# A change to a kernel

A Trainium2 kernel in raw Bass. Each change is traced through the code before it is run; then its result is given, and at the end why.

## The inputs

From the reference program:

~~~python
kernel_name = 'mk_cond_resid_d2_seqx_r2_552d44'
~~~

The reference program's inputs, by name, type and shape:

~~~text
x: float32 [4, 1024, 512]
itok_B_0_15: int32 [4]
itok_B_0_2: int32 [4]
L0_cond_fc1_w: float32 [2048, 512]
L0_cond_fc1_b: float32 [2048]
L0_cond_fc2_w: float32 [384, 2048]
L0_cond_fc2_b: float32 [384]
L0_cond_experts_w: float32 [16, 128, 2048]
L0_cond_experts_b: float32 [16, 128]
L1_cond_W1: float32 [512, 128]
L1_cond_b1: float32 [128]
L1_cond_v: float32 [128]
~~~

## The kernel

This version passes the check below. Parts that the changes do not touch are left out, as marked.

~~~python
import concourse.bass as bass
from concourse import mybir
from contextlib import ExitStack
NB, SEQ, D = 4, 1024, 512
HID, SHARED, PART = 2048, 384, 128
A = 128
P = 128
TT = 512
HC, DC, OC = HID // P, D // P, D // P
CH = SEQ // P
CT = TT // P
NEG = -1.0e30
GROUPS = 4
OUTS = 4
# ... lines 15 to 23 left out
PAIRS = HC // 2
KH = DC // 2
W = KH * P
A11, A12, S3, A22, S1, S2, S4 = range(7)
B11, B21, B22, T1, T2, T3, T4 = range(7)
BLOCKS = 7
P1, P5, P6, P3, P7, P2, P4 = range(7)
W_OF = {P1: A11, P5: S1, P6: S2, P3: S4, P7: S3, P2: A12, P4: A22}
X_OF = {P1: B11, P5: T1, P6: T2, P3: B22, P7: T3, P2: B21, P4: T4}
X_USER = {x: p for p, x in X_OF.items()}
# ... lines 34 to 44 stand in the diff
PLAIN_W = [A11, A21, A12, A22]
UNITS = 2 * HC
# ... lines 47 to 49 left out
POST_P = {(0, 2): [("ysum", oc) for oc in range(OC)], (1, 0): [("x1", oc) for oc in range(OC)], (1, 1): [("attn",)],
          (1, 2): [("xn", 0), ("xn", 1)], (2, 0): [("score",), ("xn", 2)], (2, 1): [("xn", 3), ("stats",)],
          (2, 2): [("bc", 0)], (3, 0): [("bc", 1), ("expE",), ("expPW", 0)], (3, 1): [("sums",), ("sums1",)],
          (4, 0): [("expPW", 1)], (4, 1): [("den", 0, CH), ("pool", 0)], (4, 2): [("pool", 1)],
          (5, 0): [("pool", 2), ("pool", 3)], (5, 1): [("pool", 4)], (5, 2): [("pool", 5)], (6, 0): [("pool", 6)],
# ... lines 55 to 65 stand in the diff
              ("den", 0, BC)] + [("pool", c) for c in range(BC)] + [("den", BC, CH)] + [("pool", c) for c in range(BC, CH)]
def body(kind):
    rows, job = {}, 0
    def numbered(tasks):
        nonlocal job
        out = []
        for task in tasks:
            out.append((task, job))
            job += task[0] in BANK
        return out
    if kind == "tail":
        rows["p", 0, 0] = numbered(TAIL_ORDER)
        return rows, job
    for p in range(PAIRS):
        for k in range(3):
            own = (POST_P if kind == "loop" else FIRST_P).get((p, k), [])
# ... lines 82 to 88 stand in the diff
TAIL, _ = body("tail")
BODIES = {"first": FIRST, "loop": LOOP, "tail": TAIL}
JB, JB_TAIL = 2, 4
assert J % JB == 0 and (J0 + (NB - 1) * J) % JB == 0
def job_of(kind, b, pos):
    return pos if kind == "first" else b * J + (J0 - J + pos)
def bank_of(kind, pos):
    return pos % JB_TAIL if kind == "tail" else (pos if kind == "first" else J0 + pos) % JB
# ... lines 97 to 101 left out
    return next(pos for (where, _, _), tasks in BODIES[kind].items() for k, pos in tasks if where == place and k == task)
# ... lines 103 to 107 left out
def build(nc, x, tok_e, tok_t, fc1_w, fc2_w, exp_w, exp_b, W1, biases, out):
# ... lines 109 to 111 left out
    with ctx:
# ... lines 113 to 120 left out
        def sem(name):
            return ctx.enter_context(nc.semaphore(name))
        w1s = nc.dram_tensor("w1s", (PAIRS, P, BLOCKS, 2, W), f32, kind="Internal").ap()
# ... lines 124 to 126 left out
        w1c = sb("w1c", [P, BLOCKS, 2, W], f32r)
# ... lines 128 to 165 left out
        xr = [xra[:, 0, :], xra[:, 1, :], xrb[:, 0, :], xrb[:, 1, :]]
        exr = exth[:, 0, :]
        xnhf, xnlf = over("xnh", "stageh", CH), over("xnl", "stagel", CH)
        w1raw = [xnhf[:, 4 + 2 * i:6 + 2 * i, :].rearrange("p a (j n) -> p (a j) n", j=2) for i in range(2)]
# ... lines 170 to 173 left out
        xhead = [hst[:, 8 + i, :] for i in range(4)]
# ... lines 175 to 181 left out
        xr_in, xhead_in = [sem(f"xr_in{i}") for i in range(4)], [sem(f"xhead_in{i}") for i in range(4)]
        xres_in = [sem(f"xres_in{i}") for i in range(OC)]
        w1raw_in, w2raw_in = [sem(f"w1raw_in{i}") for i in range(2)], [sem(f"w2raw_in{i}") for i in range(4)]
        w1_in, w1_out = [sem(f"w1_in{g}") for g in range(4)], [sem(f"w1_out{g}") for g in range(4)]
        w2_in, w2_out = [sem(f"w2_in{i}") for i in range(W2R)], [sem(f"w2_out{i}") for i in range(W2R)]
        ex_in, ex_out = sem("ex_in"), [sem(f"ex_out{i}") for i in range(2)]
        bias_in, expb_in, W1_in, type_in = sem("bias_in"), sem("expb_in"), sem("W1_in"), sem("type_in")
        out_put = [sem(f"out_put{i}") for i in range(OUTS)]
        const_done, mask_done = sem("const_done"), sem("mask_done")
        gstep = sem("gstep")
        vz_done = sem("vz_done")
        job_done = sem("job_done")
        bank_read = [sem(f"bank_read{i}") for i in range(JB_TAIL)]
        fc1_done, fc2_done = sem("fc1_done"), sem("fc2_done")
        snap_done, add_done, gelu_done = sem("snap_done"), sem("add_done"), sem("gelu_done")
        hshi, hslo = sem("hshi"), sem("hslo")
        w1hi, w1lo, w2hi, w2lo = sem("w1hi"), sem("w1lo"), sem("w2hi"), sem("w2lo")
        exhi, exlo = sem("exhi"), sem("exlo")
# ... lines 200 to 206 stand in the diff
        passed = sem("passed")
        Ehi, Elo = sem("Ehi"), sem("Elo")
        PWhi, Plo, Wlo = sem("PWhi"), sem("Plo"), sem("Wlo")
        sumhi = sem("sumhi")
        rd_done, row_sum, xfull_done = sem("rd_done"), sem("row_sum"), sem("xfull_done")
        NCHAIN, DIAG = 10, 3
        def wait(eng, s, value):
            if not (isinstance(value, int) and value <= 0):
                eng.wait_ge(s, value)
        def wait_used(eng, kind, b, pos):
            eng.wait_ge(bank_read[bank_of(kind, pos)], bank_turn(kind, b, pos) + 1)
        def gate(eng, s, value):
            wait(eng, s, value)
            eng.sem_inc(passed, 1)
# ... lines 221 to 227 left out
        def products(b, p, i):
            return b * (PAIRS * 7) + (p * 7 + i + 1)
        def steps(b, p, per, more):
            return b * (PAIRS * per) + (p * per + more)
# ... lines 232 to 238 stand in the diff
            return b * NX + (i + 1)
        def x_ready(kind, x_, k):
            return HEAD_SPLITS.index((x_, k)) if kind == "first" else k * BLOCKS + X_SPLITS.index(x_)
# ... lines 242 to 245 left out
        def _(sp):
            def x_rows(b, d, t):
                return batch_of(x, b)[:, d * P:(d + 1) * P, t * TT:(t + 1) * TT].rearrange("o p n -> (o p) n")
            def load_x(b, k, j):
                i, t = X_BLOCK_ROWS[j]
                sp.dma_start(xr[j], x_rows((b + 1) % NB, i * KH + k, t)).then_inc(xr_in[j], 16)
            def load_residual(b, t, oc):
                sp.dma_start(x1T[:, oc, :], x_rows(b, oc, t)).then_inc(xres_in[oc], 16)
            def load_w1(b, p, g):
                lo_, hi_, i = W_GROUPS[g]
                gate(sp, fc1_done, products(b, p, i))
                sp.dma_start(w1c[:, lo_:hi_, :, :].bitcast(f32), w1s[(p + 1) % PAIRS][:, lo_:hi_, :, :]).then_inc(w1_in[g], 16)
# ... lines 258 to 262 left out
            def load_w1raw(p):
                lo_ = 2 * p % HC
                sp.dma_start(w1raw[p % 2].rearrange("p (a j) n -> p a j n", a=2),
                             fc1_w[:, lo_:lo_ + 2, :].rearrange("p a (j n) -> p a j n", j=2)).then_inc(w1raw_in[p % 2], 16)
            def load_w2raw(n, e):
                sp.dma_start(w2raw[n % 4][:, 0:SHARED], fc2_w[:, n, :]).then_inc(w2raw_in[n % 4], 16)
                sp.dma_start(w2raw[n % 4][:, SHARED:D], batch_of(exp_w, e)[:, :, n, :].rearrange("o p n -> (o p) n")
                             ).then_inc(w2raw_in[n % 4], 16)
# ... lines 271 to 277 stand in the diff
                sp.dma_start(w2s[n], w2c[:, slot, :, 0:SHARED].bitcast(f32)).then_inc(w2_out[slot], 16)
                sp.dma_start(exs[0, n], w2c[:, slot, :, SHARED:D].bitcast(f32)).then_inc(w2_out[slot], 16)
            def load_ex(b, k, e):
                gate(sp, exlo, b * 4 + k)
                sp.dma_start(exr.rearrange("p (c n) -> p c n", c=4),
                             batch_of(exp_w, e)[:, :, 4 * k:4 * k + 4, :].rearrange("o p c n -> (o p) c n")
                             ).then_inc(ex_in, 16)
            def put_ex(b, k):
                gate(sp, exlo, b * 4 + (k + 1))
                tiles = slice(4 * (k % 2), 4 * (k % 2) + 4)
                for i, part_ in enumerate((Ph, Pl)):
                    sp.dma_start(batch_of(exs, b + 1)[:, 4 * k:4 * k + 4, :, i, :].rearrange("o c p n -> p (o c) n"),
                                 part_[:, tiles, :].bitcast(f32)).then_inc(ex_out[k % 2], 16)
            def put_rows(kind, b, tasks):
                for task, pos in tasks:
# ... lines 293 to 295 left out
                    rows = last_rows[:, c, :] if kind == "tail" else oo[:, c % OUTS, :]
                    if kind == "tail":
                        sp.wait_ge(bank_read[bank_of(kind, pos)], bank_turn(kind, b, pos) + 1)
                    else:
                        gate(sp, row_sum, b * CH + (c + 1 - CH))
                    sp.dma_start(batch_of(out, b - 1)[:, c * P:(c + 1) * P, :].rearrange("o p n -> (o p) n"), rows
                                 ).then_inc(out_put[c % OUTS], 16)
            def expert_of(b):
                return sp.value_load(batch_of(tok_e, b).rearrange("(o n) -> o n", o=1), min_val=0, max_val=exp_w.shape[0] - 1)
            def first_step(p, e, e1):
# ... lines 306 to 377 stand in the diff
                            load_residual(b, 1, oc)
                    if u == 14:
                        for i in range(2):
                            gate(sp, ex_out[i], b * 64 + 64)
                    gate(sp, fc2_done, units(b, n, OC, OC))
                    if kind == "first" and n + 4 - HC < HC:
                        sp.wait_ge(w2_out[n % W2R], 32 * ((n + 4 - HC) // W2R + 1))
                    load_w2(b + (n + 4) // UNITS, (n + 4) % UNITS)
            def part(kind, b):
# ... lines 387 to 392 left out
                e1 = expert_of((b + 1) % NB)
                for p in range(PAIRS):
                    if kind == "first":
                        first_step(p, e, e1)
                    else:
                        loop_step(b, p, e1)
                second_half(kind, b)
            def load_x_head(j, k):
# ... lines 401 to 411 stand in the diff
            run(sp, part)
            for i in range(OUTS):
                sp.wait_ge(out_put[i], 16 * NB * CH // OUTS)
            for i in range(4):
                sp.wait_ge(xr_in[i], 16 * (2 * NB + 1))
                sp.wait_ge(w1_in[i], 16 * ((NB - 1) * PAIRS + 1))
            for i in range(2):
                sp.wait_ge(ex_out[i], 64 * NB)
# ... lines 420 to 422 left out
        def _(pool):
# ... lines 424 to 433 left out
            def sum_w1(p):
                raw = w1raw[p % 2]
                pool.wait_ge(w1raw_in[p % 2], 16 * (p // 2 + 1))
                wait(pool, w1lo, 4 * p - 2 if p > 1 else 0)
                nc.gpsimd.tensor_tensor(wS[:, 0, :], raw[:, 2, :], raw[:, 3, :], ALU.add).then_inc(w1sum, 1)
                pool.wait_ge(w1sum, 4 * p + 1 - 4)
                nc.gpsimd.tensor_tensor(wS[:, 1, :], wS[:, 0, :], raw[:, 0, :], ALU.subtract).then_inc(w1sum, 1)
                pool.wait_ge(w1sum, 4 * p + 2 - 4)
# ... lines 442 to 489 stand in the diff
                e = pool.value_load(tok_e[b:b + 1].rearrange("(o n) -> o n", o=1), min_val=0, max_val=exp_b.shape[0] - 1)
                pool.dma_start(bcol[:, R_EXP + b:R_EXP + b + 1], batch_of(exp_b, e).rearrange("o p -> p o")).then_inc(expb_in, 16)
# ... lines 492 to 505 left out
            for gr in range(GROUPS):
                rows = slice(32 * gr, 32 * gr + 32)
# ... lines 508 to 523 left out
            before_masks, per_mask = counted[0], 10
            for p in range(4, PAIRS + 1):
# ... lines 526 to 533 stand in the diff
                    made[0] += 1
                    ins.then_inc(gstep, 1)
                    gate(pool, gstep, b * per_mask + (before_masks - per_mask + made[0]))
                gate(pool, type_in, b * 16)
# ... lines 538 to 540 left out
                then(nc.gpsimd.tensor_tensor(tyf[:, 3:4], tyf[:, 1:2], tyf[:, 2:3], ALU.add))
# ... lines 542 to 547 left out
                nc.gpsimd.tensor_tensor(TM[:, :], TM[:, :], K0[:, :], ALU.add).then_inc(mask_done, 1)
                if kind == "tail":
                    pool.wait_ge(hslo, units(NB - 1, HC + CH))
                    for c in range(CH):
                        if c >= CT:
                            wait_used(pool, kind, b, at(kind, "p", ("xn", c % CT)))
                        nc.gpsimd.tensor_tensor(xfull[:, c, :], xnh[:, c, :].bitcast(f32), xnl[:, c, :].bitcast(f32),
                                                ALU.add).then_inc(xfull_done, 1)
                    return
                for p in range(PAIRS):
                    for k in range(3):
                        for task, pos in LOOP["p", p, k]:
                            if task[0] == "pool":
                                c = task[1]
# ... lines 562 to 569 stand in the diff
            def three(ps, ah, al, bh, bl, first, last, onto=False):
                nc.tensor.matmul(ps, ah, bh, start=first, stop=False, skip_group_check=onto)
                nc.tensor.matmul(ps, ah, bl, start=False, stop=False, skip_group_check=onto)
                return nc.tensor.matmul(ps, al, bh, start=False, stop=last, skip_group_check=onto)
            def product(kind, b, p, i):
                bank, w, x_, g = hA if i in IN_A else hF, W_OF[i], X_OF[i], GROUP_OF[i]
                if kind == "first":
                    pe.wait_ge(w1lo, 4 * p + g + 1)
                else:
                    pe.wait_ge(w1_in[g], b * (16 * PAIRS) + 16 * (p + 1 - PAIRS))
                if i == P1:
                    wait(pe, gelu_done, steps(b, p, 4, 0))
                elif i == P5:
                    wait(pe, add_done, stage(b, p, 0))
# ... lines 584 to 587 left out
                for k in range(KH):
                    if p == (kind == "first"):
                        pe.wait_ge(xlo, splits_of_x(b, x_ready(kind, x_, k)))
                    cols = slice(k * P, (k + 1) * P)
                    last = three(bank[:, :], w1c[:, w, 0, cols], w1c[:, w, 1, cols], xch[:, x_, k, :], xcl[:, x_, k, :],
                                 k == 0 and i in (P1, P5, P2), k == KH - 1, i not in (P1, P5, P2))
                last.then_inc(fc1_done, 1)
            def plain_pair():
                for i, (w, x_, m) in enumerate(PLAIN):
                    pe.wait_ge(w1lo, PLAIN_W.index(w) + 1)
                    for k in range(KH):
# ... lines 599 to 604 left out
                        last = three(hp[m][:, :], w1c[:, w, 0, cols], w1c[:, w, 1, cols], xh, xl, i < 4 and k == 0, i >= 4 and k == KH - 1)
# ... lines 606 to 623 left out
            def job(kind, b, place, task, pos):
# ... lines 625 to 629 left out
                if task[0] == "xn":
# ... lines 631 to 634 left out
                    for i in range(OC):
                        last = nc.tensor.transpose(bank[:, i * P:(i + 1) * P], x1T[:, i, c * P:(c + 1) * P], ident[:, :])
                elif task[0] == "attn":
                    if kind == "first":
                        pe.wait_ge(W1lo, 1)
                    for dc in range(DC):
                        pe.wait_ge(x1lo, T * OC + (dc + 1))
                        last = three(bank[:, :], W1h[:, dc, :], W1l[:, dc, :], x1h[t][:, dc, :], x1l[t][:, dc, :],
                                     dc == 0, dc == DC - 1)
                elif task[0] == "score":
# ... lines 645 to 647 left out
                    for i in range(CT):
                        last = nc.tensor.matmul(bank[0:CH, 0:P], vz[:, t * CT + i, :], th[t][:, i * P:(i + 1) * P],
# ... lines 650 to 662 left out
                elif task[0] == "sums":
                    pe.wait_ge(Elo, b)
                    wait_used(pe, kind, b, at(kind, place, ("xn", CT - 1)))
                    for c in range(CH):
                        nc.tensor.matmul(bank[:, :], E4[:, c, :], xnh[:, c, :], start=(c == 0), stop=False)
                        last = nc.tensor.matmul(bank[:, :], E4[:, c, :], xnl[:, c, :], start=False, stop=(c == CH - 1))
                elif task[0] == "sums1":
                    last = nc.tensor.matmul(bank[:, 0:2], E1[:, :, :].rearrange("p g c -> p (g c)"), ones2[:, :],
                                            start=True, stop=True)
                elif task[0] == "den":
# ... lines 673 to 676 left out
                    for c in range(c0, c1):
# ... lines 678 to 680 left out
                        last = nc.tensor.matmul(two, Ws[:, c, :], B1s[:, :], start=False, stop=True)
                elif task[0] == "pool":
                    c = task[1]
                    three(bank[:, :], Ph[:, c, :], Pl[:, c, :], xnh[:, c, :], xnl[:, c, :], True, False)
                    last = nc.tensor.matmul(bank[:, :], Ws[:, c, :], Bs[:, :], start=False, stop=True)
# ... lines 686 to 729 left out
        def _(act):
            def hi(out_, in_):
                return nc.scalar.activation(out_, in_, ACT.Copy)
            def split_w1(p, g):
                lo_, hi_, i = W_GROUPS[g]
                raw = wS[:, 0:3, :] if g == 1 else w1raw[p % 2][:, lo_:hi_, :]
                if g in (0, 2):
                    act.wait_ge(w1raw_in[p % 2], 16 * (p // 2 + 1))
                else:
                    act.wait_ge(w1sum, 4 * p + (3 if g == 1 else 4) - 4)
                if p > 1:
                    act.wait_ge(fc1_done, products(0, p - 1, i))
                    act.wait_ge(w1_out[g], 16 * (p - 1))
                elif g != 1:
# ... lines 744 to 750 stand in the diff
                act.wait_ge(w2raw_in[n % 4], 32 * (n // 4 + 1))
                if n >= W2R:
                    act.wait_ge(fc2_done, units(0, n - W2R, OC, OC))
                    act.wait_ge(w2_out[slot], 32 * (n // W2R))
                hi(w2c[:, slot, 0, :], w2raw[n % 4]).then_inc(w2hi, 1)
            def snap(kind, b, p, i):
                bank, to, order = {P1: (hA, gb[:, 0, :], 1), P5: (hF, hst[:, 2 * p + 1, :], 2), P6: (hA, hst[:, 2 * p, :], 3)}[i]
# ... lines 758 to 764 left out
                elif p >= 4 and p < 6:
                    act.wait_ge(xlo, NX)
                act.wait_ge(fc1_done, products(b, p, i))
                hi(to, bank[:, :]).then_inc(snap_done, 1)
            def gelu(b, p, order):
                m = 2 * p + (order in (2, 4))
                tile = {1: hst[:, 2 * p, :], 2: hst[:, 2 * p + 1, :], 3: gb[:, 0, :], 4: gb[:, 1, :]}[order]
                if order < 4:
                    act.wait_ge(add_done, stage(b, p, order))
                else:
                    act.wait_ge(fc1_done, products(b, p, P4))
                    wait(act, hslo, units(b, 2 * p, 1, 0))
                nc.scalar.activation(tile, hA[:, :] if order == 4 else tile, ACT.Gelu, bias=bcol[:, R_FC1 + m:R_FC1 + m + 1]
                                     ).then_inc(gelu_done, 1)
            def gelu_plain(m):
                tile, done = [(gb[:, 0, :], 4), (gb[:, 1, :], 5), (hst[:, 0, :], 6), (hst[:, 1, :], 7)][m]
                act.wait_ge(fc1_done, done)
                nc.scalar.activation(tile, hp[m][:, :], ACT.Gelu, bias=bcol[:, R_FC1 + m % 2:R_FC1 + m % 2 + 1]
                                     ).then_inc(gelu_done, 1)
            def split_h(b, n):
                s = n % HC
                if n < HC:
                    tile = gb[:, s % 2, :]
                    act.wait_ge(gelu_done, steps(b, s // 2, 4, 3 + s % 2))
                else:
                    tile = hst[:, s, :]
                    act.wait_ge(gelu_done, steps(b, s // 2, 4, 1 + s % 2))
                before, m = hs_before(b, n)
                wait(act, fc2_done, units(before, m, OC, OC))
                hi(hs[:, n % HSR, 0, :], tile).then_inc(hshi, 1)
            def task_part(kind, b, place, task, pos):
# ... lines 796 to 799 left out
                if task[0] == "xc":
                    k, x_ = task[1] // BLOCKS, X_SPLITS[task[1] % BLOCKS]
# ... lines 802 to 808 stand in the diff
                    k = task[1]
                    act.wait_ge(ex_in, b * 64 + 16 * (k + 1))
                    if k == 0:
                        act.wait_ge(xlo, splits_of_x(b, NX - 1))
                    wait(act, ex_out[k % 2], b * 64 + 32 * (k // 2))
                    hi(Ph[:, 4 * (k % 2):4 * (k % 2) + 4, :].rearrange("p c n -> p (c n)"), exr).then_inc(exhi, 1)
                elif task[0] == "W1":
                    act.wait_ge(W1_in, 16)
                    hi(W1h[:, :, :].rearrange("p c a -> p (c a)"), W1raw).then_inc(W1hi, 1)
                elif task[0] == "x1":
                    oc = task[1]
                    act.wait_ge(ysum, T * OC + (oc + 1))
# ... lines 821 to 824 left out
                    hi(x1h[t][:, oc, :], x1T[:, oc, :]).then_inc(x1hi, 1)
# ... lines 826 to 835 left out
                elif task[0] == "expPW":
# ... lines 837 to 841 left out
                    act.wait_ge(ex_out[h], b * 64 if kind == "tail" else b * 64 + 64)
# ... lines 843 to 846 left out
                elif task[0] == "sums":
                    hi(Bs[:, :], bank[:, :]).then_inc(sumhi, 1)
                elif task[0] == "sums1":
                    hi(B1s[:, :], bank[:, 0:2]).then_inc(sumhi, 1)
            def step(kind, b, p):
                def tasks(k):
# ... lines 853 to 869 stand in the diff
                gelu(b, p, 1)
                gelu(b, p, 2)
                if kind == "first":
                    split_w2(2 * p + 1)
                tasks(1)
                gelu(b, p, 3)
                split_h(b, 2 * p)
# ... lines 877 to 882 left out
            def part(kind, b):
# ... lines 884 to 887 left out
                for p in range(PAIRS):
                    step(kind, b, p)
                for u in range(HC):
                    split_h(b, HC + u)
                    for task, pos in BODIES[kind]["u", u, 0]:
                        task_part(kind, b, "u", task, pos)
            def split_head(x_, k):
                src, landed = (xr, xr_in) if k == 0 else (xhead, xhead_in)
# ... lines 896 to 902 stand in the diff
                act.wait_ge(landed[1], 16)
                hi(b12h[:, k, :], src[1]).then_inc(b12hi, 1)
            split_plain(A11)
            split_head(B11, 0)
            split_head(B11, 1)
            split_plain(A21)
# ... lines 909 to 911 left out
            split_head(B21, 0)
            split_head(B21, 1)
            split_plain(A22)
            split_head(B22, 0)
# ... lines 916 to 936 stand in the diff
            def lo(out_, in_, hi_):
                return nc.vector.tensor_tensor(out_, in_, hi_.bitcast(f32), ALU.subtract)
            def task_part(kind, b, place, task, pos):
                t, T = half_of(place, b)
                bk = bank_of(kind, pos)
# ... lines 942 to 948 stand in the diff
                elif task[0] == "ex":
                    k = task[1]
                    dve.wait_ge(exhi, b * 4 + (k + 1))
                    tiles = slice(4 * (k % 2), 4 * (k % 2) + 4)
                    lo(Pl[:, tiles, :].rearrange("p c n -> p (c n)"), exr, Ph[:, tiles, :].rearrange("p c n -> p (c n)")
                       ).then_inc(exlo, 1)
                elif task[0] == "W1":
# ... lines 956 to 963 left out
                elif task[0] == "ysum":
                    oc = task[1]
# ... lines 966 to 973 left out
                elif task[0] == "x1":
                    oc = task[1]
# ... lines 976 to 1006 left out
                elif task[0] == "expE":
# ... lines 1008 to 1010 left out
                    for gr in range(GROUPS - 1):
                        last = nc.vector.tensor_copy(diagonal[:, 32 * gr:32 * gr + (CH - 1) * (P + 1) + 1:P + 1], Ef[:, :])
# ... lines 1013 to 1039 left out
                elif task[0] == "pool":
                    c = task[1]
                    if c >= OUTS and kind != "tail":
                        dve.wait_ge(out_put[c % OUTS], b * (16 * CH // OUTS) + 16 * (c // OUTS - CH // OUTS))
                    if c == 0 or kind == "tail" and c == BC:
                        dve.wait_ge(rd_done, b + c // BC)
                    if kind == "tail":
                        dve.wait_ge(xfull_done, c + 1)
                        nc.vector.scalar_tensor_tensor(last_rows[:, c, :], bank[:, :], rd[:, c:c + 1], xfull[:, c, :],
                                                       ALU.mult, ALU.add).then_inc(used, 1)
# ... lines 1050 to 1055 stand in the diff
            def maxima(b):
                nc.vector.tensor_tensor_scan(G8[:, P - 1::-1], s8[:, P - 1::-1], s8[:, P - 1::-1], NEG, ALU.max, ALU.max
# ... lines 1058 to 1060 left out
            def row_maxima(b):
                nc.vector.tensor_tensor(Ef[:, :], st[:, 0:CH], st[:, CH:2 * CH], ALU.subtract).then_inc(chain, 1)
# ... lines 1063 to 1070 left out
            def split_w1(p, g):
                lo_, hi_, _ = W_GROUPS[g]
                raw = wS[:, 0:3, :] if g == 1 else w1raw[p % 2][:, lo_:hi_, :]
                dve.wait_ge(w1hi, 4 * p + g + 1)
                lo(w1c[:, lo_:hi_, 1, :], raw, w1c[:, lo_:hi_, 0, :]).then_inc(w1lo, 1)
            def split_w2(n):
                slot = n % W2R
                dve.wait_ge(w2hi, n + 1)
                lo(w2c[:, slot, 1, :], w2raw[n % 4], w2c[:, slot, 0, :]).then_inc(w2lo, 1)
            def add(b, p, order):
                tile, bank, i = {1: (hst[:, 2 * p, :], hF, P3), 2: (hst[:, 2 * p + 1, :], hA, P7), 3: (gb[:, 0, :], hF, P2)}[order]
                dve.wait_ge(fc1_done, products(b, p, i))
                dve.wait_ge(snap_done, stage(b, p, 3))
                nc.vector.tensor_tensor(tile, bank[:, :], tile, ALU.add).then_inc(add_done, 1)
            def split_h(b, n):
                s = n % HC
                tile = gb[:, s % 2, :] if n < HC else hst[:, s, :]
                dve.wait_ge(hshi, units(b, n, 1, 1))
                lo(hs[:, n % HSR, 1, :], tile, hs[:, n % HSR, 0, :]).then_inc(hslo, 1)
            def step(kind, b, p):
                def tasks(k):
# ... lines 1092 to 1110 stand in the diff
                add(b, p, 3)
                split_h(b, 2 * p)
                split_h(b, 2 * p + 1)
                if kind == "first":
                    split_w1(p + 1, 2)
                    split_w1(p + 1, 3)
                tasks(2)
# ... lines 1118 to 1128 left out
            def split_plain(w):
                dve.wait_ge(w1hi, PLAIN_W.index(w) + 1)
                lo(w1c[:, w, 1, :], w1raw[0][:, w, :], w1c[:, w, 0, :]).then_inc(w1lo, 1)
            def split_head(x_, k):
                src = xr if k == 0 else xhead
                dve.wait_ge(xhi, HEAD_SPLITS.index((x_, k)) + 1)
                lo(xcl[:, x_, k, :], src[X_TILE[x_]], xch[:, x_, k, :]).then_inc(xlo, 1)
# ... lines 1136 to 1178 stand in the diff
    import concourse.bacc as bacc
    from concourse.bass_utils import run_bass_kernel_spmd
    by = {name: np.asarray(a) for name, a in inputs.items()}
    columns = lambda a: a.reshape(-1, P).T
    fc1_w = by["L0_cond_fc1_w"].reshape(HC, P, DC, P).transpose(3, 0, 2, 1).reshape(P, HC, D)
# ... lines 1184 to 1201 left out
~~~

## The check

Each version is built for the chip and then run in the instruction-level simulator with its race detector on. The run must end, and the outputs must be finite and agree with the reference within bounds. A version can fail by a data race, a semaphore race, a deadlock, NaN or inf, wrong values, a read of memory that it has not written, or a refusal by the build. The simulator fills memory that was never written with NaN and refuses most reads of bytes that still belong to an earlier tile.

## Change 1, to the kernel above

~~~diff
--- before.py
+++ after.py
@@ -34,11 +34,11 @@
 IN_A = (P1, P6, P7, P4)
 W_GROUPS = [(0, 1, P1), (4, 7, P3), (1, 2, P2), (2, 4, P4)]
 GROUP_OF = {P1: 0, P5: 1, P6: 1, P3: 1, P7: 3, P2: 2, P4: 3}
-X_SPLITS = [B11, B21, B22, T1, T3, T2, T4]
+X_SPLITS = [B11, T1, B22, T3, T2, B21, T4]
 X_TILE = {B11: 0, B21: 2, B22: 3, T1: 0, T3: 1, T2: 3, T4: 2}
 X_BLOCK_ROWS = [(0, 0), (0, 1), (1, 0), (1, 1)]
 HEAD_SPLITS = [(x, k) for x in (B11, B21, B22, T1, T2, T3, T4) for k in range(KH)]
-HEAD_SUMS = [T1, T3, T2, T4]
+X_SUMS = [T1, T3, T2, T4]
 NX = BLOCKS * KH
 A21, B12 = S3, T1
 PLAIN = [(A11, B11, 0), (A21, B11, 1), (A11, B12, 2), (A21, B12, 3), (A12, B21, 0), (A22, B21, 1), (A12, B22, 2), (A22, B22, 3)]
@@ -55,11 +55,13 @@
           (6, 1): [("pool", 7)]}
 POST_U = {1: [("ysum", oc) for oc in range(OC)], 2: [("x1", 0)], 3: [("x1", 1)], 4: [("x1", 2)], 5: [("x1", 3)],
           6: [("attn",)], 7: [("xn", 0)], 8: [("xn", 1)], 9: [("xn", 2)], 10: [("xn", 3)], 11: [("score",)]}
-PREP_U = {0: [0, 1], 2: [2], 3: [3], 4: [4], 5: [5], 6: [6], 8: [7], 9: [8, 9], 10: [10], 11: [11], 12: [12], 13: [13]}
+PREP_U = {0: [("xc", 0), ("xs", 0)], 2: [("xc", 1), ("xs", 1)], 3: [("xc", 2)], 4: [("xc", 3), ("xs", 2)],
+          5: [("xc", 4), ("xc", 5)], 6: [("xs", 3)], 7: [("xc", 6)], 8: [("xc", 7), ("xs", 4)], 9: [("xc", 8), ("xs", 5)],
+          10: [("xc", 9)], 11: [("xc", 10), ("xs", 6)], 12: [("xc", 11), ("xc", 12)], 13: [("xs", 7)], 14: [("xc", 13)]}
 EX_P = [(0, 0), (0, 1), (1, 1), (1, 2)]
 EX_FIRST = [(2, 1), (3, 1), (4, 1), (5, 1)]
-FIRST_P = {(2, 0): [("W1",)]}
-X_LOADS = {5: (1, 4), 6: (0, 5), 7: (2, 6), 8: (3, 6)}
+FIRST_P = {(6, 0): [("W1",)]}
+X_LOADS = {5: ((0, 1), 3, 2), 7: ((3,), 4, 3), 8: ((2,), 6, 3)}
 TAIL_ORDER = [("ysum", 0), ("x1", 0), ("ysum", 1), ("x1", 1), ("ysum", 2), ("x1", 2), ("ysum", 3), ("x1", 3),
               ("attn",), ("xn", 0), ("score",), ("xn", 1), ("stats",),
               ("expE",), ("xn", 2), ("xn", 3), ("bc", 0), ("bc", 1), ("sums",), ("sums1",), ("expPW", 0), ("expPW", 1),
@@ -82,7 +84,7 @@
             ex = EX_P if kind == "loop" else EX_FIRST
             rows["p", p, k] = numbered([("ex", i) for i, place in enumerate(ex) if place == (p, k)] + own)
     for u in range(HC):
-        rows["u", u, 0] = numbered(POST_U.get(u, []) + [("xc", i) for i in PREP_U.get(u, [])])
+        rows["u", u, 0] = numbered(POST_U.get(u, []) + PREP_U.get(u, []))
     return rows, job
 FIRST, J0 = body("first")
 LOOP, J = body("loop")
@@ -200,7 +202,7 @@
         w1sum = sem("w1sum")
         W1hi, W1lo = sem("W1hi"), sem("W1lo")
         xsum, hsum, xhi, xlo, xnhi = sem("xsum"), sem("hsum"), sem("xhi"), sem("xlo"), sem("xnhi")
-        b12hi, b12lo = sem("b12hi"), sem("b12lo")
+        b12hi, b12lo, plain_in = sem("b12hi"), sem("b12lo"), sem("plain_in")
         ysum, x1hi, x1lo = sem("ysum"), sem("x1hi"), sem("x1lo")
         chain = sem("chain")
         exp_done = sem("exp_done")
@@ -232,7 +234,7 @@
         def stage(b, p, more):
             return b * (PAIRS * 3) + (p * 3 + more - 3)
         def sums_of_x(b, i):
-            return b * 8 + (4 + i + 1)
+            return b * 8 + (i + 1)
         def units(b, n, per=1, more=0):
             return b * (UNITS * per) + (n * per + more)
         def splits_of_x(b, i):
@@ -271,7 +273,8 @@
             def put_w1(p, g):
                 lo_, hi_, _ = W_GROUPS[g]
                 sp.wait_ge(w1lo, 4 * p + g + 1)
-                sp.dma_start(w1s[p % PAIRS][:, lo_:hi_, :, :], w1c[:, lo_:hi_, :, :].bitcast(f32)).then_inc(w1_out[g], 16)
+                sp.dma_start(w1s[p % PAIRS][:, lo_:hi_, :, :], w1c[:, lo_:hi_, :, :].bitcast(f32)
+                             ).then_inc(w1_out[g] if p < PAIRS else w1_in[g], 16)
             def put_w2(n):
                 slot = n % W2R
                 sp.wait_ge(w2lo, n + 1)
@@ -306,72 +309,84 @@
                 if p + 2 <= PAIRS:
                     sp.wait_ge(w1lo, 4 * p + 4)
                     load_w1raw(p + 2)
+                if p == 1:
+                    load_ex(0, 0, e1)
+                if p == PAIRS - 1:
+                    for i in range(2):
+                        sp.wait_ge(ex_out[i], 64)
+                    load_x(0, 0, 0)
+                    load_x(0, 0, 1)
                 put_w1(p + 1, 0)
                 if p == 0:
+                    for g in (1, 2, 3):
+                        put_w1(1, g)
                     sp.wait_ge(fc1_done, products(0, 0, P4))
                     sp.dma_start(W1raw, W1).then_inc(W1_in, 16)
                 for n in (2 * p, 2 * p + 1):
                     put_w2(n)
                     if n + 4 < HC:
                         load_w2raw(n + 4, e)
-                    if n % 2 == 0:
+                    if n % 2 == 0 and p > 0:
                         put_w1(p + 1, 1)
-                        if (p, 1) in EX_FIRST:
-                            load_ex(0, EX_FIRST.index((p, 1)), e1)
                 if (p, 1) in EX_FIRST:
-                    put_ex(0, EX_FIRST.index((p, 1)))
-                if p == 4:
+                    k = EX_FIRST.index((p, 1))
+                    put_ex(0, k)
+                    if k < 3:
+                        load_ex(0, k + 1, e1)
+                if p == 5:
                     for oc in range(OC):
                         load_residual(0, 0, oc)
-                if p == 6:
-                    for i in range(2):
-                        sp.wait_ge(ex_out[i], 64)
-                    for j in (0, 1, 3, 2):
-                        load_x(0, 0, j)
                 if p == PAIRS - 1:
+                    load_x(0, 0, 3)
+                    load_x(0, 0, 2)
                     for n in (12, 13):
                         sp.wait_ge(fc2_done, units(0, n, OC, OC))
                         sp.wait_ge(w2_out[n % W2R], 32 * (n // W2R + 1))
                         load_w2(0, n + 4)
-                put_w1(p + 1, 2)
-                put_w1(p + 1, 3)
-                if p == PAIRS - 1:
-                    for g in range(4):
-                        sp.wait_ge(w1_out[g], 16 * PAIRS)
-                        load_w1(0, p, g)
+                if p > 0:
+                    put_w1(p + 1, 2)
+                    put_w1(p + 1, 3)
             def loop_step(b, p, e1):
+                if p == 0:
+                    load_ex(b, 0, e1)
                 load_w1(b, p, 0)
                 if p == PAIRS - 1:
-                    for j in (0, 1, 3, 2):
-                        load_x(b, 0, j)
+                    for oc in range(OC):
+                        gate(sp, out_put[oc], b * (16 * CH // OUTS))
+                        load_residual(b, 0, oc)
                 for k in range(3):
-                    if (p, k) in EX_P:
-                        load_ex(b, EX_P.index((p, k)), e1)
                     put_rows("loop", b, LOOP["p", p, k])
                     if k == 0:
                         load_w1(b, p, 1)
                         gate(sp, fc2_done, units(b, 2 * p - 2, OC, OC))
                         load_w2(b, 2 * p + 2)
+                        if p == PAIRS - 1:
+                            load_x(b, 0, 0)
+                            load_x(b, 0, 1)
                     elif k == 1:
                         load_w1(b, p, 2)
                         load_w1(b, p, 3)
                         gate(sp, fc2_done, units(b, 2 * p - 1, OC, OC))
                         load_w2(b, 2 * p + 3)
+                        if p == PAIRS - 1:
+                            load_x(b, 0, 3)
+                            load_x(b, 0, 2)
                     if (p, k) in EX_P:
-                        put_ex(b, EX_P.index((p, k)))
+                        i = EX_P.index((p, k))
+                        put_ex(b, i)
+                        if i < 3:
+                            load_ex(b, i + 1, e1)
                 if p == PAIRS - 2:
                     gate(sp, job_done, job_of("loop", b, at("loop", "p", ("pool", CH - 1))) + 1)
-                if p == PAIRS - 1:
-                    for oc in range(OC):
-                        gate(sp, out_put[oc], b * (16 * CH // OUTS))
-                        load_residual(b, 0, oc)
             def second_half(kind, b):
                 for u in range(HC):
                     n = 14 + u
                     if u in X_LOADS:
-                        j, last = X_LOADS[u]
-                        gate(sp, xlo, splits_of_x(b + 1, last))
-                        load_x(b, 1, j)
+                        tiles, split, total = X_LOADS[u]
+                        gate(sp, xlo, splits_of_x(b + 1, split))
+                        gate(sp, xsum, sums_of_x(b, total))
+                        for j in tiles:
+                            load_x(b, 1, j)
                     if u == 12:
                         gate(sp, job_done, job_of(kind, b, at(kind, "u", ("xn", CT - 1))) + 1)
                         for oc in range(OC):
@@ -401,11 +416,18 @@
                 i, t = X_BLOCK_ROWS[j]
                 to, done = (xr, xr_in) if k == 0 else (xhead, xhead_in)
                 sp.dma_start(to[j], x_rows(0, i * KH + k, t)).then_inc(done[j], 16)
-            load_w1raw(0)
-            for j in range(4):
+            def load_plain(m):
+                sp.dma_start(w1raw[0][:, m:m + 3:2, :], fc1_w[:, 0:2, m * W:(m + 1) * W]).then_inc(w1raw_in[0] if m else plain_in, 16)
+            load_plain(0)
+            for j in (0, 1):
                 load_x_head(j, 0)
                 load_x_head(j, 1)
+            load_plain(1)
+            load_x_head(2, 0)
+            load_x_head(2, 1)
             load_w1raw(1)
+            load_x_head(3, 0)
+            load_x_head(3, 1)
             e = expert_of(0)
             for n in range(4):
                 load_w2raw(n, e)
@@ -442,48 +464,12 @@
                 nc.gpsimd.tensor_tensor(wS[:, 2, :], raw[:, 1, :], wS[:, 1, :], ALU.subtract).then_inc(w1sum, 1)
                 pool.wait_ge(w1sum, 4 * p + 3 - 4)
                 nc.gpsimd.tensor_tensor(raw[:, 2, :], raw[:, 0, :], raw[:, 2, :], ALU.subtract).then_inc(w1sum, 1)
-            def sum_x(b, k):
-                def seen(x_):
-                    gate(pool, xlo, splits_of_x(b + 1, k * BLOCKS + X_SPLITS.index(x_)))
-                def summed(i):
-                    gate(pool, xsum, sums_of_x(b, 4 * k + i - 1))
-                def landed(j):
-                    gate(pool, xr_in[j], b * 32 + (32 + 16 * k))
-                landed(0)
-                landed(1)
-                seen(B11)
-                nc.gpsimd.tensor_tensor(xr[0], xr[1], xr[0], ALU.subtract).then_inc(xsum, 1)
-                landed(3)
-                summed(1)
-                nc.gpsimd.tensor_tensor(xr[1], xr[3], xr[1], ALU.subtract).then_inc(xsum, 1)
-                seen(B22)
-                summed(2)
-                nc.gpsimd.tensor_tensor(xr[3], xr[3], xr[0], ALU.subtract).then_inc(xsum, 1)
-                landed(2)
-                seen(B21)
-                summed(3)
-                nc.gpsimd.tensor_tensor(xr[2], xr[2], xr[3], ALU.subtract).then_inc(xsum, 1)
-            def sum_head():
-                for j in (0, 1):
-                    pool.wait_ge(xhead_in[j], 16)
-                pool.wait_ge(xlo, HEAD_SPLITS.index((B11, 1)) + 1)
-                nc.gpsimd.tensor_tensor(xhead[0], xhead[1], xhead[0], ALU.subtract).then_inc(xsum, 1)
-                pool.wait_ge(xhead_in[3], 16)
-                pool.wait_ge(b12lo, 2)
-                pool.wait_ge(xsum, 1)
-                nc.gpsimd.tensor_tensor(xhead[1], xhead[3], xhead[1], ALU.subtract).then_inc(xsum, 1)
-                pool.wait_ge(xlo, HEAD_SPLITS.index((B22, 1)) + 1)
-                pool.wait_ge(xsum, 2)
-                nc.gpsimd.tensor_tensor(xhead[3], xhead[3], xhead[0], ALU.subtract).then_inc(xsum, 1)
-                pool.wait_ge(xsum, 3)
-                nc.gpsimd.tensor_tensor(xhead[2], xhead[2], xhead[3], ALU.subtract).then_inc(xsum, 1)
             pool.dma_start(bcol[:, 0:NFIX], biases).then_inc(bias_in, 16)
             link(nc.gpsimd.memset(ident[:, :], 0.0))
             mark(ident[:, :], -1, P, 1, equal=True, fill=1.0).then_inc(const_done, 1)
             link(nc.gpsimd.memset(ones8[:, :], 1.0))
             link(nc.gpsimd.memset(ones2[:, :].bitcast(f32), 1.0))
             link(nc.gpsimd.memset(vz[:, :, :], 0.0))
-            sum_head()
             sum_w1(1)
             pool.wait_ge(const_done, 1)
             for b in range(NB):
@@ -526,8 +512,6 @@
                 sum_w1(p)
             def part(kind, b):
                 if kind == "first":
-                    for k in range(KH):
-                        sum_x(b, k)
                     return
                 made = [0]
                 def then(ins):
@@ -562,8 +546,6 @@
                                 wait_used(pool, kind, b, pos)
                                 nc.gpsimd.tensor_tensor(oo[:, c % OUTS, :], oo[:, c % OUTS, :], xnl[:, c, :].bitcast(f32),
                                                         ALU.add).then_inc(row_sum, 1)
-                for k in range(KH):
-                    sum_x(b, k)
             run(pool, part)
         @block.tensor
         def _(pe):
@@ -744,7 +726,7 @@
                     act.wait_ge(fc1_done, {0: 2, 2: 6, 3: 7}[g])
                 hi(w1c[:, lo_:hi_, 0, :], raw).then_inc(w1hi, 1)
             def split_plain(w):
-                act.wait_ge(w1raw_in[0], 16)
+                act.wait_ge(plain_in if w in (A11, A21) else w1raw_in[0], 16)
                 hi(w1c[:, w, 0, :], w1raw[0][:, w, :]).then_inc(w1hi, 1)
             def split_w2(n):
                 slot = n % W2R
@@ -802,7 +784,7 @@
                     if x_ in (B11, B21, B22):
                         act.wait_ge(xr_in[X_TILE[x_]], b * 32 + (32 + 16 * k))
                     else:
-                        act.wait_ge(xsum, sums_of_x(b, 4 * k + HEAD_SUMS.index(x_)))
+                        act.wait_ge(xsum, sums_of_x(b, 4 * k + X_SUMS.index(x_)))
                     act.wait_ge(fc1_done, products(b, PAIRS - 1, X_USER[x_]))
                     hi(xch[:, x_, k, :], xr[X_TILE[x_]]).then_inc(xhi, 1)
                 elif task[0] == "ex":
@@ -853,17 +835,26 @@
                     for task, pos in BODIES[kind]["p", p, k]:
                         task_part(kind, b, "p", task, pos)
                 if kind == "first" and p == 0:
-                    split_w2(0)
-                    split_h(b, 0)
-                    split_h(b, 1)
-                    split_w2(1)
                     return
+                early = kind == "first" and p == 1
                 snap(kind, b, p, P1)
                 snap(kind, b, p, P5)
-                if kind == "first":
+                if early:
+                    split_head(T3, 0)
+                    split_head(T3, 1)
+                    split_w1(1, 2)
+                    split_w1(1, 3)
+                elif kind == "first":
                     split_w1(p + 1, 0)
                     split_w2(2 * p)
                 snap(kind, b, p, P6)
+                if early:
+                    split_head(T4, 0)
+                    split_head(T4, 1)
+                    split_h(b, 1)
+                    split_w2(1)
+                    split_w1(p + 1, 0)
+                    split_w2(2 * p)
                 tasks(0)
                 if kind == "first":
                     split_w1(p + 1, 1)
@@ -896,7 +887,7 @@
                 if x_ in (B11, B21, B22):
                     act.wait_ge(landed[X_TILE[x_]], 16)
                 else:
-                    act.wait_ge(hsum if k == 0 else xsum, HEAD_SUMS.index(x_) + 1)
+                    act.wait_ge(hsum, X_SUMS.index(x_) * KH + k + 1)
                 hi(xch[:, x_, k, :], src[X_TILE[x_]]).then_inc(xhi, 1)
             def split_b12(k):
                 src, landed = (xr, xr_in) if k == 0 else (xhead, xhead_in)
@@ -916,21 +907,17 @@
             split_head(B22, 1)
             split_head(T1, 0)
             split_head(T1, 1)
+            split_w1(1, 0)
+            split_w1(1, 1)
             act.wait_ge(bias_in, 16)
-            split_w1(1, 0)
+            gelu_plain(0)
+            split_w2(0)
             split_head(T2, 0)
             split_head(T2, 1)
-            gelu_plain(0)
             gelu_plain(1)
-            split_w1(1, 1)
+            split_h(0, 0)
             gelu_plain(2)
             gelu_plain(3)
-            split_head(T3, 0)
-            split_head(T3, 1)
-            split_w1(1, 2)
-            split_w1(1, 3)
-            split_head(T4, 0)
-            split_head(T4, 1)
             run(act, part)
         @block.vector
         def _(dve):
@@ -942,7 +929,9 @@
                 bank, used = jb[bk], bank_read[bk]
                 if task[0] in ("score", "stats", "bc", "den", "pool"):
                     dve.wait_ge(job_done, job_of(kind, b, pos) + 1)
-                if task[0] == "xc":
+                if task[0] == "xs":
+                    sum_of_x(b, task[1] // 4, X_SUMS[task[1] % 4])
+                elif task[0] == "xc":
                     k, x_ = task[1] // BLOCKS, X_SPLITS[task[1] % BLOCKS]
                     dve.wait_ge(xhi, splits_of_x(b + 1, task[1]))
                     lo(xcl[:, x_, k, :], xr[X_TILE[x_]], xch[:, x_, k, :]).then_inc(xlo, 1)
@@ -1050,6 +1039,15 @@
                         return
                     nc.vector.scalar_tensor_tensor(oo[:, c % OUTS, :], bank[:, :], rd[:, c:c + 1], xnh[:, c, :].bitcast(f32),
                                                    ALU.mult, ALU.add).then_inc(used, 1)
+            def sum_of_x(b, k, x_):
+                to, a, c = {T1: (0, 1, 0), T3: (1, 3, 1), T2: (3, 3, 0), T4: (2, 2, 3)}[x_]
+                split_before = {T1: B11, T2: B22, T4: B21}.get(x_)
+                if x_ in (T1, T3):
+                    dve.wait_ge(xr_in[a], b * 32 + (32 + 16 * k))
+                if split_before is not None:
+                    dve.wait_ge(xlo, splits_of_x(b + 1, k * BLOCKS + X_SPLITS.index(split_before)))
+                wait(dve, xsum, sums_of_x(b, 4 * k + X_SUMS.index(x_) - 1))
+                nc.vector.tensor_tensor(xr[to], xr[a], xr[c], ALU.subtract).then_inc(xsum, 1)
             def link(ins, b, number):
                 ins.then_inc(chain, 1)
                 dve.wait_ge(chain, b * NCHAIN + (number - NCHAIN))
@@ -1092,19 +1090,26 @@
                     for task, pos in BODIES[kind]["p", p, k]:
                         task_part(kind, b, "p", task, pos)
                 if kind == "first" and p == 0:
-                    split_w2(0)
-                    split_h(b, 0)
+                    return
+                if kind == "first" and p == 1:
+                    add(b, p, 1)
+                    split_head(T4, 0)
+                    split_head(T4, 1)
+                    add(b, p, 2)
                     split_h(b, 1)
                     split_w2(1)
-                    return
-                if kind == "first":
                     split_w1(p + 1, 0)
                     split_w2(2 * p)
-                tasks(0)
-                if kind == "first":
                     split_w1(p + 1, 1)
-                add(b, p, 1)
-                add(b, p, 2)
+                else:
+                    if kind == "first":
+                        split_w1(p + 1, 0)
+                        split_w2(2 * p)
+                    tasks(0)
+                    add(b, p, 1)
+                    if kind == "first":
+                        split_w1(p + 1, 1)
+                    add(b, p, 2)
                 if kind == "first":
                     split_w2(2 * p + 1)
                 tasks(1)
@@ -1136,43 +1141,50 @@
             def split_b12(k):
                 dve.wait_ge(b12hi, k + 1)
                 lo(b12l[:, k, :], (xr if k == 0 else xhead)[1], b12h[:, k, :]).then_inc(b12lo, 1)
-            def sum_head(x_):
-                to, a, b = {T1: (0, 1, 0), T3: (1, 3, 1), T2: (3, 3, 0), T4: (2, 2, 3)}[x_]
+            def sum_head(x_, k):
+                src = xr if k == 0 else xhead
+                to, a, c = {T1: (0, 1, 0), T3: (1, 3, 1), T2: (3, 3, 0), T4: (2, 2, 3)}[x_]
                 split_before = {T1: B11, T2: B22, T4: B21}.get(x_)
+                if x_ in (T1, T3):
+                    dve.wait_ge((xr_in if k == 0 else xhead_in)[a], 16)
                 if split_before is None:
-                    dve.wait_ge(b12lo, 1)
+                    dve.wait_ge(b12lo, k + 1)
                 else:
-                    dve.wait_ge(xlo, HEAD_SPLITS.index((split_before, 0)) + 1)
-                wait(dve, hsum, HEAD_SUMS.index(x_))
-                nc.vector.tensor_tensor(xr[to], xr[a], xr[b], ALU.subtract).then_inc(hsum, 1)
+                    dve.wait_ge(xlo, HEAD_SPLITS.index((split_before, k)) + 1)
+                wait(dve, hsum, X_SUMS.index(x_) * KH + k)
+                nc.vector.tensor_tensor(src[to], src[a], src[c], ALU.subtract).then_inc(hsum, 1)
             split_plain(A11)
             split_head(B11, 0)
             split_head(B11, 1)
             split_plain(A21)
             split_b12(0)
             split_b12(1)
-            sum_head(T1)
+            sum_head(T1, 0)
+            sum_head(T1, 1)
             split_plain(A12)
             split_head(B21, 0)
             split_head(B21, 1)
             split_plain(A22)
             split_head(B22, 0)
             split_head(B22, 1)
-            sum_head(T3)
-            sum_head(T2)
             split_head(T1, 0)
             split_head(T1, 1)
-            sum_head(T4)
             split_w1(1, 0)
+            split_w1(1, 1)
+            sum_head(T3, 0)
+            sum_head(T3, 1)
+            sum_head(T2, 0)
+            sum_head(T2, 1)
+            split_w2(0)
             split_head(T2, 0)
             split_head(T2, 1)
-            split_w1(1, 1)
+            split_h(0, 0)
             split_head(T3, 0)
             split_head(T3, 1)
             split_w1(1, 2)
             split_w1(1, 3)
-            split_head(T4, 0)
-            split_head(T4, 1)
+            sum_head(T4, 0)
+            sum_head(T4, 1)
             run(dve, part)
 def kernel(**inputs):
     import numpy as np
~~~

### Trace

1. The diff, hunk by hunk.
   - Constants: `X_SPLITS` reordered; `HEAD_SUMS` becomes `X_SUMS`; `PREP_U` now carries `("xc", i)` and `("xs", i)` tasks; `FIRST_P` moves `W1` to (6, 0); `X_LOADS` becomes tuples (tiles, split, total).
   - `body`: the "u" rows append `PREP_U` directly.
   - Semaphores: `plain_in` added; `sums_of_x` loses its offset of 4.
   - `put_w1`: for p = PAIRS it increments `w1_in[g]` instead of `w1_out[g]`.
   - `first_step`, `loop_step`, `second_half` on SP: order of `load_ex`, `load_x`, `load_residual` and the puts; the final reload of w1c is removed.
   - SP head: `load_plain` in two parts (`plain_in`, `w1raw_in[0]`), x tiles interleaved.
   - Pool: `sum_x` and `sum_head` removed.
   - ACT: `split_plain` waits, the `xc` wait, the p = 0 and p = 1 steps, `split_head` on `hsum`, the order of the head.
   - DVE: `sum_of_x` and `sum_head(x_, k)` take over the sums; steps 0 and 1 and the head are reordered.

2. Constants. HID = 2048 gives HC = 16 and PAIRS = 8. D = 512 gives DC = 4 and KH = 2, so W = 256 and NX = 14.

3. `put_w1(8, g)` and `w1_in`. Is pair 0 still in w1c for the loop's first product, and is w1s written before it is read? The product at b = 1, p = 0 waits for `b * (16 * PAIRS) + 16 * (p + 1 - PAIRS)` = 128 - 112 = 16, which is the put itself. w1c already holds the pair, and `load_w1(1, 0, g)` is gated by `fc1_done` of a product that waited for that 16, so the put's reads end before the overwrite. `split_w1(8, g)` on ACT waits `w1_out[g]` for 16 * 7, so puts 1 to 7 have landed by then. The end wait is 16 * (3 * 8 + 1): 24 loads and one put, which agrees.

4. `load_plain`. Do the halves cover all four blocks? `m:m + 3:2` gives blocks 0 and 2 for m = 0 (A11 = 0, A21 = S3 = 2), and blocks 1 and 3 for m = 1 (A12, A22). ACT waits `plain_in` for the first two and `w1raw_in[0]` for the others. `sum_w1(2)` waits 16 * 2 on `w1raw_in[0]`: one from `load_plain(1)`, one from `load_w1raw(2)`. The counts close.

5. Head sums on DVE. `hsum` runs T1 k = 0, 1, then T3, T2, T4; each wait is `X_SUMS.index(x_) * KH + k`, so 0 through 7 in program order. T1 writes tile 0 after `xlo` of B11, which follows ACT's read through `xhi`. T3 overwrites tile 1 after `b12lo`, and T2 overwrites tile 3 after B22's split. T4 waits on B21 and on the previous sum. The DVE reads of tiles 1 and 3 have landing waits of their own for T1 and T3. T2 and T4 are ordered through the earlier waits. These accesses are ordered.

6. ACT's head in new order, with the semaphores it needs. After the plain splits come `split_w1(1, 0)`, `split_w1(1, 1)`, `act.wait_ge(bias_in, 16)`, `gelu_plain(0)`, `split_w2(0)`, T2 twice, `gelu_plain(1)`, `split_h(0, 0)`, `gelu_plain(2)`, `gelu_plain(3)`.
   - `split_w1(1, 1)` waits `w1sum` for 4 + 3 - 4 = 3, which Pool's `sum_w1(1)` supplies; with `sum_head` removed, Pool no longer depends on the x tiles before that.
   - `split_head(T2, k)` waits `hsum` for 2 * 2 + k + 1 = 5 and 6. DVE makes T3 and T2 sums after `split_w1(1, 1)`, whose `w1hi` ACT has already given. This part moves.

7. `split_h(0, 0)` in the head. Which count of `gelu_done` does it need, and who has given it? Its lines are `tile = gb[:, s % 2, :]` and `act.wait_ge(gelu_done, steps(b, s // 2, 4, 3 + s % 2))`. With b = 0 and s = 0, `steps` returns 0 * 32 + (0 * 4 + 3) = 3, so the wait is for 3.

8. Increments of `gelu_done` before that point. Each `gelu_plain(m)` ends `.then_inc(gelu_done, 1)`; the other printed producer is `gelu(b, p, order)`, also on ACT and called only from `step`, which comes later in `run(act, part)`. At the call, only `gelu_plain(0)` and `gelu_plain(1)` have been issued, so the count can reach 2. The third increment belongs to `gelu_plain(2)`, the instruction after the wait in the same stream.

9. Could the wait be skipped or met otherwise? It is a direct `act.wait_ge`, not the helper `wait`, and 3 is positive. The tile for m = 0 is `gb[:, 0, :]`, so the data is ready after one GELU, but the number asked for is that of the loop's order, in which the gb tile comes third. The Trainium skill's page on PSUM states that the ScalarE queue is strict FIFO, so `gelu_plain(2)` cannot pass the blocked split. ACT therefore stops for ever.

10. The old order. `gelu_plain` 0 to 3 all preceded `run`, and the p = 0 step then called `split_h(b, 0)` with the count at 4, so the wait for 3 held. The move into the head is what breaks it.

11. Effects elsewhere. DVE's head calls `split_h(0, 0)`, which waits `hshi` for `units(0, 0, 1, 1)` = 1, and this increment is the one ACT never makes. DVE stops there too, before T3's splits. PE at `product` p = 1, P1 waits `gelu_done` for steps(0, 1, 4, 0) = 4, also never reached. SP reaches its own waits on `w1lo` and `fc1_done` and stops.

12. Remaining changes in later steps. `split_h(b, 1)` in ACT's early step asks for 4 and would be met after all four GELUs. For loop sums, `sums_of_x(b, i)` starts at b * 8 + i + 1, consistent with 8 sums per batch on DVE only and no head sums on `xsum`. In `X_LOADS`, u = 5 asks for split index 3 and total index 2; the xs tasks 0 to 2 and xc 3 stand in rows 0 to 4, before the load. None of these is reached.

13. Weighing. The accesses before the stop (plain loads, head tiles, sums, w1c puts) are ordered by the waits quoted in steps 3 to 5, so no race is seen ahead of it. The stop does not depend on timing: ACT waits for `gelu_done` 3 when only its own later instruction can bring the count from 2 to 3. The forecast is a hang in the prologue on every schedule.

Verdict before the run: it deadlocks (chance of passing: 3 in 100).

### Result

The version deadlocked.

~~~text
DeadlockException: Deadlock detected!
simulate(): machine quiescent with 13 timeline(s) still parked — deadlock:
  Core 0: ACT waits for an instruction of its own.
  The program has branches, so an instruction said to be still to come may never run.
  Core 0: ACT is stuck at I-4234 (Activation, kernel.py:714): gelu_done (Sem158) is 2 and must be >= 3. ACT I-4236 (Activation, kernel.py:764) would add 1, but comes 1 instruction after this wait, on the same engine; 61 more instructions would add to it.
  Core 0: DVE is stuck at I-5561 (TensorTensor, kernel.py:925): hshi (Sem159) is 0 and must be >= 1. ACT I-4234 (Activation, kernel.py:714) would add 1, but ACT is stuck at it; 63 more instructions would add to it.
  Core 
~~~

## Trying a fix

Steps 7 and 8 found it: ACT's I-4234 is `split_h(0, 0)` waiting for `gelu_done` 3 at count 2, while I-4236, `gelu_plain(2)`, stands behind it. DVE's `hshi` wait follows. With its wait for 3, the split must come after `gelu_plain(2)`. The message is cut after "Core".

~~~diff
--- before.py
+++ after.py
@@ -916,6 +916,6 @@
             split_head(T2, 1)
             gelu_plain(1)
+            gelu_plain(2)
             split_h(0, 0)
-            gelu_plain(2)
             gelu_plain(3)
             run(act, part)
~~~

`gelu_plain(2)` waits only for `fc1_done` 6, from plain products whose operands DVE splits before its own `split_h(0, 0)`. The count then reaches 3, the split gives `hshi` 1 and DVE moves on. The split stays in the head, and no count changes. The remaining risk is a second fault behind the hang, in the moved loads of x, residual and expert tiles, whose overlays rest on left-out lines; a pass is more likely than not. Chance of passing: 77 in 100.

The patched version passed the check.

The run confirms that the stop is gone and that no second fault showed in the simulator; the patched version was not run on a chip. The patch cures the fault. The split stays in the head, one GELU later than the change placed it: it now starts after `gelu_plain(2)`, two GELUs later than `gb[:, 0, :]` needs, because the wait keeps the loop's number 3. Another place to mend is that number, in `split_h`, for this one call only, since the loop needs its 3.

## Why change 1 failed

The rule that decides comes from the code: a wait must not need an increment that only a later instruction of its own engine supplies. Before the change the same split ran after all four GELUs, with the count at 4. A chip would hang too: the Trainium skill's PSUM page states that the ScalarE queue is strict FIFO (not run).

The trace in hindsight. Steps 7 and 8 decided it. The message confirms the count in step 8 and DVE's wait for `hshi` in step 11.

Step 11 is false on SP: "reaches its own waits on `w1lo` and `fc1_done` and stops". DVE's completed splits give `w1lo` four plain plus two, so 6. `put_w1(1, 2)` needs 4 + 2 + 1 = 7, and SP stops there. The `fc1_done` wait of `first_step` comes after it and is never reached.

The first result settles only the stop. The later loads and sums of step 12 are settled by the patched version, which keeps those lines, for the simulator alone.

To carry over. When a split is moved ahead of some of its engine's producers, recompute the count its wait asks for and compare it with the increments issued earlier on that engine. A number made for the loop's production order may not fit a prologue that fills the same tiles in another order.
